# A change to a kernel

A Trainium2 kernel in Tile for eight cores. Each change is traced through the code before it is run; then its result is given, and at the end why.

## The inputs

From the reference program:

~~~python
kernel_name = 'mk_hybrid_d1_jaxref_r8_f5436a'
~~~

The reference program's inputs, by name, type and shape, before any split over the cores:

~~~text
L0_attn_a_x: bfloat16 [1, 2048, 256]
L0_attn_a_w_q: bfloat16 [256, 256]
L0_attn_a_w_k: bfloat16 [256, 256]
L0_attn_a_w_v: bfloat16 [256, 256]
L0_attn_a_w_o: bfloat16 [256, 256]
L0_attn_b_weight_qkv: bfloat16 [768, 256]
L0_attn_b_weight_out: bfloat16 [256, 256]
L0_ffn_SU_ug: bfloat16 [256]
L0_ffn_SU_dp: bfloat16 [1024]
L0_ffn_Wscale_ug: bfloat16 [2048]
L0_ffn_Wscale_dp: bfloat16 [256]
L0_ffn_W_up: bfloat16 [1024, 256]
L0_ffn_W_gate: bfloat16 [1024, 256]
L0_ffn_W_down: bfloat16 [256, 1024]
~~~

## The kernel

This version passes the check below.

~~~python
import numpy as np
import ml_dtypes
from contextlib import ExitStack
import concourse.bass as bass
import concourse.tile as tile
from concourse import mybir
bf = mybir.dt.bfloat16
f32 = mybir.dt.float32
ACT = mybir.ActivationFunctionType
OP = mybir.AluOpType
ET = mybir.EngineType
ALL = ("core_a", "core_b", "hbm")
GROUPS = [list(range(8))]
EPS = 1e-5
KW = 544
def input_shard_spec():
    return {
        "L0_ffn_W_up": (ALL, None),
        "L0_ffn_W_gate": (ALL, None),
        "L0_ffn_W_down": (ALL, None),
        "L0_ffn_Wscale_dp": (ALL,),
        "L0_attn_b_weight_out": (ALL, None),
    }
def _hadamard(n):
    h = np.array([[1.0]])
    while h.shape[0] < n:
        h = np.block([[h, h], [h, -h]])
    return h
def kernel(tc, ins, outs):
    nc = tc.nc
    out = outs[0]
    x = ins["L0_attn_a_x"]
    b16 = ml_dtypes.bfloat16
    ctab_np = np.zeros((128, 384 + 64), np.float32)
    ctab_np[:, 0:128] = np.eye(128)
    ctab_np[:, 128:256] = _hadamard(128)
    ctab_np[:, 256:384] = -_hadamard(128)
    for r in range(2):
        for i in range(16):
            ctab_np[64 * r + i, 384 + np.arange(4) * 16 + i] = 1.0
    ctab = nc.inline_tensor(ctab_np.astype(b16), name="ctab")
    m4_np = np.stack([((np.arange(128) // 16) % 4 == m) * 0.25 for m in range(4)], 1).astype(np.float32)
    m4tab = nc.inline_tensor(m4_np, name="m4tab")
    mt_np = np.zeros((8, 128, 128), np.float32)
    for c in range(8):
        for r in range(2):
            for i in range(16):
                mt_np[c, 64 * r + i, :] = np.where(8 * i + c - np.arange(128) >= 0, 0.0, -30000.0)
    mtab = nc.inline_tensor(mt_np.astype(b16), name="mtab")
    pid = nc.sync.partition_id()
    with ExitStack() as st:
        cp = st.enter_context(tc.sbuf_pool(name="cp", bufs=1))
        wp = st.enter_context(tc.sbuf_pool(name="wp", bufs=3))
        pps = st.enter_context(tc.psum_pool(name="pps", bufs=2))
        ppa = st.enter_context(tc.psum_pool(name="ppa", bufs=1))
        ppm = st.enter_context(tc.psum_pool(name="ppm", bufs=2))
        def mm_tile(shape, dtype=f32):
            return ppm.tile(shape, dtype, name="mm", tag="mm")
        ct = cp.tile([128, 448], bf, name="ct")
        m4 = cp.tile([128, 4], f32, name="m4")
        mT = cp.tile([128, 128], bf, name="mT")
        xo = cp.tile([128, 2, 256], bf, name="xo")
        xr = cp.tile([128, 256], bf, name="xr")
        xs = [cp.tile([128, 1 if g < 2 else 2, 256], bf, name="x%d" % g) for g in range(5)]
        wq = cp.tile([128, 2, 256], bf, name="wq")
        wk = cp.tile([128, 2, 256], bf, name="wk")
        wv = cp.tile([128, 2, 256], bf, name="wv")
        wo = cp.tile([128, 2, 256], bf, name="wo")
        def wview(name):
            return ins[name].rearrange("(c p) f -> p c f", p=128)
        nc.scalar.dma_start(out=xs[0][:], in_=x[0, 0:128, :].rearrange("(c p) d -> p c d", p=128))
        xov = x[0].rearrange("(h i e) d -> i h e d", h=2, e=8)
        nc.sync.dma_start(out=xo[:], in_=xov[:, :, bass.ds(pid, 1), :].rearrange("i h e d -> i h (e d)"))
        nc.scalar.dma_start(out=ct[:], in_=ctab[:, :])
        nc.scalar.dma_start(out=wk[:], in_=wview("L0_attn_a_w_k"))
        nc.sync.dma_start(out=wq[:], in_=wview("L0_attn_a_w_q"))
        nc.sync.dma_start(out=xs[1][:], in_=x[0, 128:256, :].rearrange("(c p) d -> p c d", p=128))
        nc.sync.dma_start(out=mT[:], in_=mtab[bass.ds(pid, 1), :, :].rearrange("e p f -> p (e f)"))
        nc.sync.dma_start(out=wv[:], in_=wview("L0_attn_a_w_v"))
        nc.sync.dma_start(out=xs[2][:], in_=x[0, 256:512, :].rearrange("(c p) d -> p c d", p=128))
        nc.sync.dma_start(out=xr[:], in_=x[0, 1024:2048, :].rearrange("(e p) d -> e p d", p=128)[bass.ds(pid, 1), :, :].rearrange("e p d -> p (e d)"))
        for g in range(3, 5):
            nc.sync.dma_start(out=xs[g][:], in_=x[0, 256 * (g - 1):256 * g, :].rearrange("(c p) d -> p c d", p=128))
        wu = cp.tile([128, 2, 256], bf, name="wu")
        wd = cp.tile([32, 1024], bf, name="wd")
        wob = cp.tile([32, 256], bf, name="wob")
        wvb = cp.tile([128, 2, 256], bf, name="wvb")
        wsc = cp.tile([128, 2], bf, name="wsc")
        wsd = cp.tile([32, 1], bf, name="wsd")
        su = cp.tile([128, 2], bf, name="su")
        sdp = cp.tile([128, 8], bf, name="sdp")
        nc.gpsimd.dma_start(out=m4[:], in_=m4tab[:, :])
        nc.sync.dma_start(out=wu[:, 0, :], in_=ins["L0_ffn_W_up"][:, :])
        nc.sync.dma_start(out=wu[:, 1, :], in_=ins["L0_ffn_W_gate"][:, :])
        nc.sync.dma_start(out=wd[:], in_=ins["L0_ffn_W_down"][:, :])
        nc.sync.dma_start(out=wob[:], in_=ins["L0_attn_b_weight_out"][:, :])
        nc.sync.dma_start(out=wvb[:], in_=ins["L0_attn_b_weight_qkv"].rearrange("(t c p) e -> t p c e", t=3, p=128)[2])
        with nc.allow_non_contiguous_dma(reason="small scale vectors"):
            nc.sync.dma_start(out=wsc[:], in_=ins["L0_ffn_Wscale_ug"].rearrange("(g c p) -> p g c", g=2, c=8)[:, :, bass.ds(pid, 1)].rearrange("p g c -> p (g c)"))
            nc.sync.dma_start(out=wsd[:], in_=ins["L0_ffn_Wscale_dp"].rearrange("(p f) -> p f", f=1))
            nc.sync.dma_start(out=su[:], in_=ins["L0_ffn_SU_ug"].rearrange("(c p) -> p c", p=128))
            nc.sync.dma_start(out=sdp[:], in_=ins["L0_ffn_SU_dp"].rearrange("(c p) -> p c", p=128))
        nc.sync.dma_start(out=wo[:], in_=wview("L0_attn_a_w_o"))
        ident = ct[:, 0:128]
        Hm = ct[:, 128:256]
        Hn = ct[:, 256:384]
        irep = ct[:, 384:448].rearrange("p (m q) -> p m q", m=4)
        nhalf = cp.tile([128, 4], f32, name="nhalf")
        warm = cp.tile([128, 512], bf, name="warm")
        every = cp.tile([128, 8, 832], bf, name="every")
        kvl = [cp.tile([128, KW], bf, name="kv%d" % j) for j in range(8)]
        kvs = cp.tile([128, KW], bf, name="kvs")
        kvr = cp.tile([128, 8 * KW], bf, name="kvr")
        qm = [cp.tile([128, 4, 2, 128], bf, name="qm%d" % h) for h in range(2)]
        og = [cp.tile([128, 8, 256], bf, name="og%d" % b) for b in range(2)]
        def kt(j, r, hg):
            if j < 8:
                return kvl[j][64 * r:64 * r + 64, hg * 128:(hg + 1) * 128]
            o = (j - 8) * KW
            return kvr[64 * r:64 * r + 64, o + hg * 128:o + (hg + 1) * 128]
        def vaug(j, h):
            t, o = (kvl[j], 0) if j < 8 else (kvr, (j - 8) * KW)
            return t[:, o + 256 + 17 * h:o + 288 + 17 * h]
        def ln_stats(src, mv):
            s6 = wp.tile([128, 6], f32, name="s6")
            nc.vector.bn_stats(s6[:], src)
            nc.vector.bn_aggr(mv, s6[:])
        def ln_rstd(mv, rs, n):
            ve = wp.tile([128, 4], f32, name="ve")
            nc.gpsimd.tensor_scalar(ve[:, 0:n], mv[:, 0:n, 1], EPS, 1.0, op0=OP.add, op1=OP.mult)
            nc.gpsimd.tensor_tensor(rs[:, 0:n], ve[:, 0:n], nhalf[:, 0:n], op=OP.pow)
        def norm_dve(dst, src, mv, rs, i):
            nc.vector.tensor_scalar(dst, src, mv[:, i, 0:1], rs[:, i:i + 1], op0=OP.subtract, op1=OP.mult)
        def transposes(src):
            pt = mm_tile([128, 2, 128], bf)
            for c in range(2):
                nc.tensor.transpose(pt[:, c, :], src[:, c * 128:(c + 1) * 128], ident)
            return pt
        def kv_mm(xnT):
            pk = mm_tile([128, 512])
            for hg in range(2):
                for c in range(2):
                    nc.tensor.matmul(pk[:, hg * 128:(hg + 1) * 128], lhsT=wk[:, c, hg * 128:(hg + 1) * 128], rhs=xnT[:, c, :], start=(c == 0), stop=(c == 1))
            for c in range(2):
                nc.tensor.matmul(pk[:, 256:512], lhsT=xnT[:, c, :], rhs=wv[:, c, :], start=(c == 0), stop=(c == 1))
            return pk
        acc = [ppa.tile([128, 4, 128], f32, name="acc%d" % b, tag="acc%d" % b) for b in range(2)]
        first = [[True] * 4, [True] * 4]
        def make_sets(b, j):
            n = 128 - max(0, 16 * (j - 8 * b))
            return [(b, j, (0,)), (b, j, (1,))] if n > 64 else [(b, j, (0, 1))]
        def emit_scores(s):
            b, j, hgs = s
            jd = j - 8 * b
            q0 = max(0, 16 * jd)
            n = 128 - q0
            ps = pps.tile([128, 2, 512], f32, name="ps", tag="ps")
            for hi, hg in enumerate(hgs):
                ov = [ps[:, r, hi * 4 * n:(hi + 1) * 4 * n].rearrange("p (m q) -> p m q", m=4) for r in range(2)]
                for r in range(2):
                    nc.tensor.matmul(ov[r], lhsT=kt(j, r, hg), rhs=qm[b][64 * r:64 * r + 64, :, hg, q0:128], start=True, stop=(jd < 0))
                if jd >= 0:
                    for r in range(2):
                        nc.tensor.matmul(ov[r][:, :, 0:16], lhsT=mT[64 * r:64 * r + 64, :], rhs=irep[64 * r:64 * r + 64, :, :], start=False, stop=True)
            w = len(hgs) * 4 * n
            pt = wp.tile([128, 2, 512], bf, name="pt", tag="pt", bufs=4)
            nc.scalar.activation(pt[:, :, 0:w], ps[:, :, 0:w], ACT.Exp)
            return pt
        def emit_pv(s, pt, last):
            b, j, hgs = s
            q0 = max(0, 16 * (j - 8 * b))
            n = 128 - q0
            for hi, hg in enumerate(hgs):
                for r in range(2):
                    for m in range(4):
                        h = hg * 8 + r * 4 + m
                        o = (hi * 4 + m) * n
                        nc.tensor.matmul(acc[b][32 * m:32 * m + 32, hg * 2 + r, q0:128], lhsT=vaug(j, h), rhs=pt[:, r, o:o + n],
                                         start=first[b][m], stop=last, skip_group_check=True, tile_position=(0, 32 * m))
                        first[b][m] = False
        done = set()
        xnk = {}
        def ones(dst):
            nc.gpsimd.memset(dst[:, 256:528].rearrange("p (h a) -> p h a", a=17)[:, :, 16:17], 1.0)
            nc.gpsimd.memset(dst[:, 528:KW], 1.0)
        def src_of(j):
            if j == "r":
                return xr[:]
            if j < 2:
                return xs[j][:, 0, :]
            return xs[2 + (j - 2) // 2][:, j % 2, :]
        def ln_chunks(js):
            n = len(js)
            mv = wp.tile([128, 2, 2], f32, name="mvp")
            rs = wp.tile([128, 2], f32, name="rsp")
            for i, j in enumerate(js):
                ln_stats(src_of(j), mv[:, i, :])
            ln_rstd(mv, rs, n)
            for i, j in enumerate(js):
                xn = wp.tile([128, 256], bf, name="xnk", bufs=4)
                nm = wp.tile([128, 1], f32, name="nmk")
                nc.gpsimd.tensor_scalar(nm[:], mv[:, i, 0:1], -1.0, 0.0, op0=OP.mult, op1=OP.add)
                nc.gpsimd.tensor_scalar(xn[:], src_of(j), nm[:], rs[:, i:i + 1], op0=OP.add, op1=OP.mult)
                xnk[j] = xn
        def chunk_T(j):
            pt = transposes(xnk[j])
            xnT = wp.tile([128, 2, 128], bf, name="xnTk")
            nc.vector.tensor_copy(xnT[:], pt[:])
            xnk[j] = xnT
        def v_evac(eng, dst, pk):
            eng(dst[:, 256:528].rearrange("p (h a) -> p h a", a=17)[:, :, 0:16], pk[:, 256:512].rearrange("p (h a) -> p h a", a=16))
        def chunk_KV(j):
            dst = kvs if j == "r" else kvl[j]
            pk = kv_mm(xnk[j])
            nc.vector.tensor_copy(dst[:, 0:256], pk[:, 0:256])
            v_evac(nc.vector.tensor_copy, dst, pk)
            done.add(j)
        def bcast(dst, src):
            with tc.collective(replica_groups=GROUPS, shared_outs=[dst], sems=1) as cc:
                (recv,) = cc.sems
                inc = cc.remote_dma_broadcast_einops(dst, src, remote_sem=recv, repeat="R p f -> S p R f")
                cc.wait_inc(recv, inc, acquire=[dst])
        def gen_chunks():
            chunk_T(1)
            yield
            chunk_KV(1)
            ln_chunks(("r", 4))
            yield
            chunk_T(2)
            yield
            chunk_KV(2)
            yield
            chunk_T("r")
            yield
            chunk_KV("r")
            bcast(kvr[:, 0:8 * KW].rearrange("p (r f) -> p r f", r=8), kvs[:])
            done.update(range(8, 16))
            yield
            chunk_T(3)
            ln_chunks((5, 6))
            yield
            chunk_KV(3)
            yield
            chunk_T(4)
            ln_chunks((7,))
            yield
            chunk_KV(4)
            yield
            for j in (5, 6, 7):
                chunk_T(j)
                yield
                chunk_KV(j)
                yield
        def q_ln(h):
            mv = wp.tile([128, 1, 2], f32, name="mvq")
            rs = wp.tile([128, 1], f32, name="rsq")
            ln_stats(xo[:, h, :], mv[:, 0, :])
            ln_rstd(mv, rs, 1)
            return mv, rs
        def q_mm(xnT):
            qp = mm_tile([128, 2, 128])
            for hg in range(2):
                for c in range(2):
                    nc.tensor.matmul(qp[:, hg, :], lhsT=wq[:, c, hg * 128:(hg + 1) * 128], rhs=xnT[:, c, :], start=(c == 0), stop=(c == 1))
            return qp
        def q_evac(h, m, qp, on_act):
            if on_act:
                nc.scalar.activation(qm[h][:, m, :, :], qp[:], ACT.Copy, scale=m4[:, m:m + 1])
            else:
                nc.vector.tensor_scalar(qm[h][:, m, :, :], qp[:], m4[:, m:m + 1], None, op0=OP.mult)
        def gen_weights():
            wsh = cp.tile([128, 832], bf, name="wsh")
            dg = wp.tile([128, 2, 128], bf, name="dg")
            wscf = wp.tile([128, 2], f32, name="wscf")
            nc.gpsimd.tensor_scalar(wscf[:], wsc[:], 1.0 / 16, 0.0, op0=OP.mult, op1=OP.add)
            for g in range(2):
                nc.gpsimd.tensor_scalar(dg[:, g, :], ident, wscf[:, g:g + 1], 0.0, op0=OP.mult, op1=OP.add)
            suf = wp.tile([128, 2], f32, name="suf")
            nc.gpsimd.tensor_scalar(suf[:], su[:], 1.0, 0.0, op0=OP.mult, op1=OP.add)
            dgd = wp.tile([32, 32], bf, name="dgd")
            wsdf = wp.tile([32, 1], f32, name="wsdf")
            nc.gpsimd.tensor_scalar(wsdf[:], wsd[:], 1.0 / 32, 0.0, op0=OP.mult, op1=OP.add)
            nc.gpsimd.tensor_scalar(dgd[:], ident[0:32, 0:32], wsdf[:, 0:1], 0.0, op0=OP.mult, op1=OP.add)
            yield
            pt = mm_tile([128, 2, 2, 128])
            for g in range(2):
                for hf in range(2):
                    nc.tensor.matmul(pt[:, g, hf, :], lhsT=wu[:, g, hf * 128:(hf + 1) * 128], rhs=dg[:, g, :], start=True, stop=True)
            T = wp.tile([128, 2, 2, 128], bf, name="Tug")
            nc.vector.tensor_copy(T[:], pt[:])
            yield
            ph = mm_tile([128, 2, 2, 128])
            for hf in range(2):
                nc.tensor.matmul(ph[:, :, hf, :], lhsT=Hm, rhs=T[:, :, 0, :], start=True, stop=False)
                nc.tensor.matmul(ph[:, :, hf, :], lhsT=(Hm if hf == 0 else Hn), rhs=T[:, :, 1, :], start=False, stop=True)
            wug = wsh[:, 0:512].rearrange("p (g h i) -> p g h i", g=2, h=2)
            for hf in range(2):
                nc.vector.tensor_scalar(wug[:, :, hf, :], ph[:, :, hf, :], suf[:, hf:hf + 1], None, op0=OP.mult)
            yield
            pd = mm_tile([128, 8, 32])
            for bb in range(8):
                nc.tensor.matmul(pd[:, bb, :], lhsT=wd[:, bb * 128:(bb + 1) * 128], rhs=dgd[:], start=True, stop=True)
            cur = wp.tile([128, 8, 32], f32, name="bf0")
            nc.vector.tensor_copy(cur[:], pd[:])
            yield
            for si, hh in enumerate((1, 2, 4)):
                nxt = wp.tile([128, 8, 32], bf if hh == 4 else f32, name="bfs%d" % si)
                cv = cur[:].rearrange("p (a t k) f -> p a t (k f)", t=2, k=hh)
                nv = nxt[:].rearrange("p (a t k) f -> p a t (k f)", t=2, k=hh)
                nc.gpsimd.tensor_tensor(nv[:, :, 0, :], cv[:, :, 0, :], cv[:, :, 1, :], op=OP.add)
                nc.gpsimd.tensor_tensor(nv[:, :, 1, :], cv[:, :, 0, :], cv[:, :, 1, :], op=OP.subtract)
                cur = nxt
            yield
            pw = mm_tile([128, 2, 32])
            for c in range(2):
                nc.tensor.matmul(pw[:, c, :], lhsT=wob[:, c * 128:(c + 1) * 128], rhs=ident[0:32, 0:32], start=True, stop=True)
            wobT = wp.tile([128, 2, 32], bf, name="wobT")
            nc.vector.tensor_copy(wobT[:], pw[:])
            yield
            pw2 = mm_tile([128, 2, 32])
            for eh in range(2):
                for c in range(2):
                    nc.tensor.matmul(pw2[:, eh, :], lhsT=wvb[:, c, eh * 128:(eh + 1) * 128], rhs=wobT[:, c, :], start=(c == 0), stop=(c == 1))
            nc.vector.tensor_copy(wsh[:, 768:832].rearrange("p (a o) -> p a o", a=2), pw2[:])
            yield
            pd2 = mm_tile([128, 8, 32])
            nc.tensor.matmul(pd2[:], lhsT=Hm, rhs=cur[:], start=True, stop=True)
            nc.vector.tensor_tensor(wsh[:, 512:768].rearrange("p (a o) -> p a o", a=8), pd2[:], sdp[:, :, None].broadcast_to([128, 8, 32]), op=OP.mult)
            yield
            bcast(every[:], wsh[:])
            done.add("w")
        def lnT(src):
            mv = wp.tile([128, 1, 2], f32, name="mvt")
            rs = wp.tile([128, 1], f32, name="rst")
            ln_stats(src[:], mv[:, 0, :])
            ln_rstd(mv, rs, 1)
            yield
            xn = wp.tile([128, 256], bf, name="xnt")
            norm_dve(xn[:], src[:], mv, rs, 0)
            yield
            pt = transposes(xn)
            xT = wp.tile([128, 2, 128], bf, name="xTt")
            nc.vector.tensor_copy(xT[:], pt[:])
            yield
            return xT
        def ffn(xin, dst, tail2):
            xT = yield from lnT(xin)
            a = wp.tile([128, 8, 128], bf, name="a_ffn")
            nu = 4 if tail2 else 2
            w = 8 // nu
            def gu(u):
                pg = mm_tile([128, 4, 128])
                pu = ppa.tile([128, 4, 128], f32, name="pu", tag="acc0") if not tail2 else mm_tile([128, 4, 128])
                for i in range(w):
                    for c in range(2):
                        nc.tensor.matmul(pg[:, i, :], lhsT=every[:, u * w + i, 256 + c * 128:256 + (c + 1) * 128], rhs=xT[:, c, :], start=(c == 0), stop=(c == 1))
                for i in range(w):
                    for c in range(2):
                        nc.tensor.matmul(pu[:, i, :], lhsT=every[:, u * w + i, c * 128:(c + 1) * 128], rhs=xT[:, c, :], start=(c == 0), stop=(c == 1))
                return pg, pu
            for u in range(nu):
                pg, pu = gu(u)
                th = wp.tile([128, 4, 128], f32, name="th")
                sg = wp.tile([128, 4, 128], f32, name="sg")
                nc.scalar.activation(th[:, 0:w, :], pg[:, 0:w, :], ACT.Tanh, scale=0.5)
                if not tail2:
                    yield
                nc.vector.scalar_tensor_tensor(sg[:, 0:w, :], th[:, 0:w, :], 1.0, pg[:, 0:w, :], op0=OP.add, op1=OP.mult)
                nc.vector.scalar_tensor_tensor(a[:, u * w:u * w + w, :], sg[:, 0:w, :], 0.5, pu[:, 0:w, :], op0=OP.mult, op1=OP.mult)
                yield
            py = mm_tile([128, 256])
            for i in range(8):
                nc.tensor.matmul(py[:], lhsT=a[:, i, :], rhs=every[:, :, 512 + i * 32:512 + (i + 1) * 32], start=(i == 0), stop=(i == 7))
            nc.vector.tensor_tensor(dst[:], py[:], xin[:], op=OP.add)
            yield
        def gen_tail(b):
            t2 = b == 1
            oc = wp.tile([128, 4, 128], bf, name="oc")
            if t2:
                nc.vector.tensor_copy(oc[:, 0:2, :], acc[b][:, 0:2, :])
                nc.scalar.activation(oc[:, 2:4, :], acc[b][:, 2:4, :], ACT.Copy)
            else:
                nc.vector.tensor_copy(oc[:], acc[b][:])
            yield
            pt = mm_tile([128, 16, 32], bf)
            for s in range(4):
                nc.tensor.transpose(pt[:, 4 * s:4 * s + 4, :].rearrange("p a b -> p (a b)"), oc[:, s, :], ident)
            rec = wp.tile([128, 16], f32, name="rec")
            nc.vector.reciprocal(rec[:], pt[:, :, 16])
            on = wp.tile([128, 256], bf, name="on")
            nc.vector.tensor_tensor(on[:].rearrange("p (h d) -> p h d", d=16), pt[:, :, 0:16], rec[:, :, None].broadcast_to([128, 16, 16]), op=OP.mult)
            yield
            pt = transposes(on)
            onT = wp.tile([128, 2, 128], bf, name="onT")
            nc.vector.tensor_copy(onT[:], pt[:])
            yield
            py = mm_tile([128, 256])
            for c in range(2):
                nc.tensor.matmul(py[:], lhsT=onT[:, c, :], rhs=wo[:, c, :], start=(c == 0), stop=(c == 1))
            xa = wp.tile([128, 256], f32, name="xa")
            nc.vector.tensor_tensor(xa[:], py[:], xo[:, b, :], op=OP.add)
            yield
            xb = wp.tile([128, 256], f32, name="xb")
            yield from ffn(xa, xb, t2)
            xT = yield from lnT(xb)
            py = mm_tile([128, 256])
            for c in range(2):
                nc.tensor.matmul(py[:], lhsT=xT[:, c, :], rhs=every[:, :, 768 + c * 32:768 + (c + 1) * 32], start=(c == 0), stop=(c == 1))
            xc = wp.tile([128, 256], f32, name="xc")
            nc.vector.tensor_tensor(xc[:], py[:], xb[:], op=OP.add)
            yield
            xd = wp.tile([128, 256], bf, name="xd")
            yield from ffn(xc, xd, t2)
            bcast(og[b][:], xd[:])
            nc.sync.dma_start(out=out[0].rearrange("(h i e) d -> h i (e d)", h=2, e=8)[b], in_=og[b][:].rearrange("p e f -> p (e f)"))
        with tc.manual_schedule(engines={ET.PE, ET.Activation, ET.DVE, ET.Pool}):
            nc.vector.memset(warm[:], 0.0)
            nc.gpsimd.memset(nhalf[:], -0.5)
            for j in range(8):
                ones(kvl[j])
            ones(kvs)
            wps = mm_tile([128, 512])
            def warmup(n):
                for _ in range(n):
                    nc.tensor.matmul(wps[:], lhsT=warm[:, 0:128], rhs=warm[:], start=True, stop=True)
            warmup(9)
            mv0 = wp.tile([128, 1, 2], f32, name="mv0")
            rs0 = wp.tile([128, 1], f32, name="rs0")
            ln_stats(src_of(0), mv0[:, 0, :])
            ln_rstd(mv0, rs0, 1)
            mq0, rq0 = q_ln(0)
            xn0 = wp.tile([128, 256], bf, name="xn0")
            norm_dve(xn0[:], src_of(0), mv0, rs0, 0)
            xq = [wp.tile([128, 256], bf, name="xq%d" % h) for h in range(2)]
            mq1, rq1 = q_ln(1)
            norm_dve(xq[0][:], xo[:, 0, :], mq0, rq0, 0)
            pt0 = transposes(xn0)
            xT0 = wp.tile([128, 2, 128], bf, name="xT0")
            nc.vector.tensor_copy(xT0[:], pt0[:])
            ptq = transposes(xq[0])
            xTq = [wp.tile([128, 2, 128], bf, name="xTq%d" % h) for h in range(2)]
            nc.vector.tensor_copy(xTq[0][:], ptq[:])
            pk = kv_mm(xT0)
            nc.scalar.activation(kvl[0][:, 0:256], pk[:, 0:256], ACT.Copy)
            qp = q_mm(xTq[0])
            for m in range(4):
                q_evac(0, m, qp, m % 2 == 1)
            norm_dve(xq[1][:], xo[:, 1, :], mq1, rq1, 0)
            v_evac(nc.vector.tensor_copy, kvl[0], pk)
            done.update((0, "q0", "q1"))
            order = [(0, 0), (1, 0), (0, 1), (1, 1), (0, 2), (1, 2), (0, 3), (0, 4), (1, 3), (0, 5), (0, 6), (1, 4), (0, 7)]
            order += [(1, j) for j in range(5, 16)]
            sets = [s for o in order for s in make_sets(*o)]
            lastset = {b: max(i for i, s in enumerate(sets) if s[0] == b) for b in range(2)}
            bg = [gen_chunks()]
            pts = {}
            def run_bg():
                for g in list(bg):
                    try:
                        next(g)
                    except StopIteration:
                        bg.remove(g)
            def scores(i):
                need = {sets[i][1], "q%d" % sets[i][0]}
                while not need <= done:
                    run_bg()
                pts[i] = emit_scores(sets[i])
            scores(0)
            ptq = transposes(xq[1])
            nc.vector.tensor_copy(xTq[1][:], ptq[:])
            ln_chunks((1,))
            scores(1)
            qp = q_mm(xTq[1])
            for m in range(4):
                q_evac(1, m, qp, False)
            ln_chunks((2, 3))
            for i, s in enumerate(sets):
                if i + 2 < len(sets):
                    scores(i + 2)
                emit_pv(s, pts.pop(i), i == lastset[s[0]])
                run_bg()
                if i == 4:
                    bg.append(gen_weights())
                if i == lastset[0]:
                    bg.append(gen_tail(0))
            bg.append(gen_tail(1))
            while bg:
                run_bg()
~~~

## The check

Each version is built for the chip and then run in the instruction-level simulator with its race detector on. The run must end, and the outputs must be finite and agree with the reference within bounds. A version can fail by a data race, a semaphore race, a deadlock, NaN or inf, wrong values, a read of memory that it has not written, or a refusal by the build. The simulator fills memory that was never written with NaN and refuses most reads of bytes that still belong to an earlier tile. Tile gives a tile its slot at its first write; tiles of one tag take their slots in the order in which the code first writes them, while other ready work may be reordered; a deadlock over slots is found when the kernel is built. The race detector takes semaphore waits and drains, with what follows from them, as order. Queue order serves between TensorE's matmuls and transposes, except in the row-tile case below; on another engine it does not order a compute instruction's write after an earlier compute instruction's read, whatever the distance. It also counts as data races, when nothing orders them, two engines on one PSUM bank and 32-partition quadrant, reads included; two matmuls from different row tiles of one tiling mode into one bank and quadrant; and two Pool instructions in which different Q7 cores both read or both write the same 16 partitions, the cores being counted from each operand's start partition. A wait on an engine's compute instruction covers its earlier compute instructions. Most reads of SBUF or PSUM bytes last written under another tensor's name are refused, padding included.

## Change 1, to the kernel above

~~~diff
--- before.py
+++ after.py
@@ -121,6 +121,13 @@
         def vaug(j, h):
             t, o = (kvl[j], 0) if j < 8 else (kvr, (j - 8) * KW)
             return t[:, o + 256 + 17 * h:o + 288 + 17 * h]
+        cols = [0]
+        def mm(o, **kw):
+            cols[0] += int(np.prod(o.shape[1:]))
+            nc.tensor.matmul(o, **kw)
+        def tr(o, i, idn):
+            cols[0] += 128
+            nc.tensor.transpose(o, i, idn)
         def ln_stats(src, mv):
             s6 = wp.tile([128, 6], f32, name="s6")
             nc.vector.bn_stats(s6[:], src)
@@ -134,16 +141,14 @@
         def transposes(src):
             pt = mm_tile([128, 2, 128], bf)
             for c in range(2):
-                nc.tensor.transpose(pt[:, c, :], src[:, c * 128:(c + 1) * 128], ident)
+                tr(pt[:, c, :], src[:, c * 128:(c + 1) * 128], ident)
             return pt
-        def kv_mm(xnT):
-            pk = mm_tile([128, 512])
+        def kv_mm(xnT, pk, pv):
             for hg in range(2):
                 for c in range(2):
-                    nc.tensor.matmul(pk[:, hg * 128:(hg + 1) * 128], lhsT=wk[:, c, hg * 128:(hg + 1) * 128], rhs=xnT[:, c, :], start=(c == 0), stop=(c == 1))
+                    mm(pk[:, hg * 128:(hg + 1) * 128], lhsT=wk[:, c, hg * 128:(hg + 1) * 128], rhs=xnT[:, c, :], start=(c == 0), stop=(c == 1))
             for c in range(2):
-                nc.tensor.matmul(pk[:, 256:512], lhsT=xnT[:, c, :], rhs=wv[:, c, :], start=(c == 0), stop=(c == 1))
-            return pk
+                mm(pv, lhsT=xnT[:, c, :], rhs=wv[:, c, :], start=(c == 0), stop=(c == 1))
         acc = [ppa.tile([128, 4, 128], f32, name="acc%d" % b, tag="acc%d" % b) for b in range(2)]
         first = [[True] * 4, [True] * 4]
         def make_sets(b, j):
@@ -178,6 +183,13 @@
                         nc.tensor.matmul(acc[b][32 * m:32 * m + 32, hg * 2 + r, q0:128], lhsT=vaug(j, h), rhs=pt[:, r, o:o + n],
                                          start=first[b][m], stop=last, skip_group_check=True, tile_position=(0, 32 * m))
                         first[b][m] = False
+        def fill(s, n):
+            b, j, hgs = s
+            hg = hgs[-1]
+            n = min(n, 256) // 128
+            if n > 0:
+                nc.tensor.matmul(acc[b][0:32, hg * 2:hg * 2 + n, :], lhsT=warm[:, 0:32], rhs=warm[:, 0:n * 128], start=False, stop=False,
+                                 skip_group_check=True, tile_position=(0, 0))
         done = set()
         xnk = {}
         def ones(dst):
@@ -198,9 +210,7 @@
             ln_rstd(mv, rs, n)
             for i, j in enumerate(js):
                 xn = wp.tile([128, 256], bf, name="xnk", bufs=4)
-                nm = wp.tile([128, 1], f32, name="nmk")
-                nc.gpsimd.tensor_scalar(nm[:], mv[:, i, 0:1], -1.0, 0.0, op0=OP.mult, op1=OP.add)
-                nc.gpsimd.tensor_scalar(xn[:], src_of(j), nm[:], rs[:, i:i + 1], op0=OP.add, op1=OP.mult)
+                nc.gpsimd.tensor_scalar(xn[:], src_of(j), mv[:, i, 0:1], rs[:, i:i + 1], op0=OP.subtract, op1=OP.mult)
                 xnk[j] = xn
         def chunk_T(j):
             pt = transposes(xnk[j])
@@ -211,7 +221,8 @@
             eng(dst[:, 256:528].rearrange("p (h a) -> p h a", a=17)[:, :, 0:16], pk[:, 256:512].rearrange("p (h a) -> p h a", a=16))
         def chunk_KV(j):
             dst = kvs if j == "r" else kvl[j]
-            pk = kv_mm(xnk[j])
+            pk = mm_tile([128, 512])
+            kv_mm(xnk[j], pk[:, 0:256], pk[:, 256:512])
             nc.vector.tensor_copy(dst[:, 0:256], pk[:, 0:256])
             v_evac(nc.vector.tensor_copy, dst, pk)
             done.add(j)
@@ -257,17 +268,10 @@
             ln_stats(xo[:, h, :], mv[:, 0, :])
             ln_rstd(mv, rs, 1)
             return mv, rs
-        def q_mm(xnT):
-            qp = mm_tile([128, 2, 128])
+        def q_mm(xnT, outs_):
             for hg in range(2):
                 for c in range(2):
-                    nc.tensor.matmul(qp[:, hg, :], lhsT=wq[:, c, hg * 128:(hg + 1) * 128], rhs=xnT[:, c, :], start=(c == 0), stop=(c == 1))
-            return qp
-        def q_evac(h, m, qp, on_act):
-            if on_act:
-                nc.scalar.activation(qm[h][:, m, :, :], qp[:], ACT.Copy, scale=m4[:, m:m + 1])
-            else:
-                nc.vector.tensor_scalar(qm[h][:, m, :, :], qp[:], m4[:, m:m + 1], None, op0=OP.mult)
+                    mm(outs_[hg], lhsT=wq[:, c, hg * 128:(hg + 1) * 128], rhs=xnT[:, c, :], start=(c == 0), stop=(c == 1))
         def gen_weights():
             wsh = cp.tile([128, 832], bf, name="wsh")
             dg = wp.tile([128, 2, 128], bf, name="dg")
@@ -285,21 +289,21 @@
             pt = mm_tile([128, 2, 2, 128])
             for g in range(2):
                 for hf in range(2):
-                    nc.tensor.matmul(pt[:, g, hf, :], lhsT=wu[:, g, hf * 128:(hf + 1) * 128], rhs=dg[:, g, :], start=True, stop=True)
+                    mm(pt[:, g, hf, :], lhsT=wu[:, g, hf * 128:(hf + 1) * 128], rhs=dg[:, g, :], start=True, stop=True)
             T = wp.tile([128, 2, 2, 128], bf, name="Tug")
             nc.vector.tensor_copy(T[:], pt[:])
             yield
             ph = mm_tile([128, 2, 2, 128])
             for hf in range(2):
-                nc.tensor.matmul(ph[:, :, hf, :], lhsT=Hm, rhs=T[:, :, 0, :], start=True, stop=False)
-                nc.tensor.matmul(ph[:, :, hf, :], lhsT=(Hm if hf == 0 else Hn), rhs=T[:, :, 1, :], start=False, stop=True)
+                mm(ph[:, :, hf, :], lhsT=Hm, rhs=T[:, :, 0, :], start=True, stop=False)
+                mm(ph[:, :, hf, :], lhsT=(Hm if hf == 0 else Hn), rhs=T[:, :, 1, :], start=False, stop=True)
             wug = wsh[:, 0:512].rearrange("p (g h i) -> p g h i", g=2, h=2)
             for hf in range(2):
                 nc.vector.tensor_scalar(wug[:, :, hf, :], ph[:, :, hf, :], suf[:, hf:hf + 1], None, op0=OP.mult)
             yield
             pd = mm_tile([128, 8, 32])
             for bb in range(8):
-                nc.tensor.matmul(pd[:, bb, :], lhsT=wd[:, bb * 128:(bb + 1) * 128], rhs=dgd[:], start=True, stop=True)
+                mm(pd[:, bb, :], lhsT=wd[:, bb * 128:(bb + 1) * 128], rhs=dgd[:], start=True, stop=True)
             cur = wp.tile([128, 8, 32], f32, name="bf0")
             nc.vector.tensor_copy(cur[:], pd[:])
             yield
@@ -313,82 +317,118 @@
             yield
             pw = mm_tile([128, 2, 32])
             for c in range(2):
-                nc.tensor.matmul(pw[:, c, :], lhsT=wob[:, c * 128:(c + 1) * 128], rhs=ident[0:32, 0:32], start=True, stop=True)
+                mm(pw[:, c, :], lhsT=wob[:, c * 128:(c + 1) * 128], rhs=ident[0:32, 0:32], start=True, stop=True)
             wobT = wp.tile([128, 2, 32], bf, name="wobT")
             nc.vector.tensor_copy(wobT[:], pw[:])
             yield
             pw2 = mm_tile([128, 2, 32])
             for eh in range(2):
                 for c in range(2):
-                    nc.tensor.matmul(pw2[:, eh, :], lhsT=wvb[:, c, eh * 128:(eh + 1) * 128], rhs=wobT[:, c, :], start=(c == 0), stop=(c == 1))
+                    mm(pw2[:, eh, :], lhsT=wvb[:, c, eh * 128:(eh + 1) * 128], rhs=wobT[:, c, :], start=(c == 0), stop=(c == 1))
             nc.vector.tensor_copy(wsh[:, 768:832].rearrange("p (a o) -> p a o", a=2), pw2[:])
             yield
             pd2 = mm_tile([128, 8, 32])
-            nc.tensor.matmul(pd2[:], lhsT=Hm, rhs=cur[:], start=True, stop=True)
+            mm(pd2[:], lhsT=Hm, rhs=cur[:], start=True, stop=True)
             nc.vector.tensor_tensor(wsh[:, 512:768].rearrange("p (a o) -> p a o", a=8), pd2[:], sdp[:, :, None].broadcast_to([128, 8, 32]), op=OP.mult)
             yield
             bcast(every[:], wsh[:])
             done.add("w")
-        def lnT(src):
+        def keep(t2, n):
+            if t2:
+                for _ in range(n):
+                    mm(ftile[0][:], lhsT=warm[:, 0:128], rhs=warm[:], start=True, stop=True)
+        ftile = [None]
+        def lnT(src, t2, scale=True):
             mv = wp.tile([128, 1, 2], f32, name="mvt")
             rs = wp.tile([128, 1], f32, name="rst")
             ln_stats(src[:], mv[:, 0, :])
+            keep(t2, 3)
             ln_rstd(mv, rs, 1)
             yield
             xn = wp.tile([128, 256], bf, name="xnt")
-            norm_dve(xn[:], src[:], mv, rs, 0)
-            yield
-            pt = transposes(xn)
+            pt = mm_tile([128, 2, 128], bf)
             xT = wp.tile([128, 2, 128], bf, name="xTt")
-            nc.vector.tensor_copy(xT[:], pt[:])
-            yield
-            return xT
-        def ffn(xin, dst, tail2):
-            xT = yield from lnT(xin)
-            a = wp.tile([128, 8, 128], bf, name="a_ffn")
-            nu = 4 if tail2 else 2
-            w = 8 // nu
-            def gu(u):
-                pg = mm_tile([128, 4, 128])
-                pu = ppa.tile([128, 4, 128], f32, name="pu", tag="acc0") if not tail2 else mm_tile([128, 4, 128])
+            if not t2:
+                if scale:
+                    norm_dve(xn[:], src[:], mv, rs, 0)
+                else:
+                    nc.vector.tensor_scalar(xn[:], src[:], mv[:, 0, 0:1], None, op0=OP.subtract)
+                yield
+                for c in range(2):
+                    tr(pt[:, c, :], xn[:, c * 128:(c + 1) * 128], ident)
+                nc.vector.tensor_copy(xT[:], pt[:])
+            else:
+                for c in range(2):
+                    cs = slice(c * 128, (c + 1) * 128)
+                    if scale:
+                        norm_dve(xn[:, cs], src[:, cs], mv, rs, 0)
+                    else:
+                        nc.vector.tensor_scalar(xn[:, cs], src[:, cs], mv[:, 0, 0:1], None, op0=OP.subtract)
+                    tr(pt[:, c, :], xn[:, cs], ident)
+                nc.vector.tensor_copy(xT[:], pt[:])
+            yield
+            return xT, rs
+        def gu(pg, pu, u, w, xT):
+            for o, base in ((pg, 256), (pu, 0)):
                 for i in range(w):
                     for c in range(2):
-                        nc.tensor.matmul(pg[:, i, :], lhsT=every[:, u * w + i, 256 + c * 128:256 + (c + 1) * 128], rhs=xT[:, c, :], start=(c == 0), stop=(c == 1))
-                for i in range(w):
-                    for c in range(2):
-                        nc.tensor.matmul(pu[:, i, :], lhsT=every[:, u * w + i, c * 128:(c + 1) * 128], rhs=xT[:, c, :], start=(c == 0), stop=(c == 1))
-                return pg, pu
-            for u in range(nu):
-                pg, pu = gu(u)
-                th = wp.tile([128, 4, 128], f32, name="th")
-                sg = wp.tile([128, 4, 128], f32, name="sg")
-                nc.scalar.activation(th[:, 0:w, :], pg[:, 0:w, :], ACT.Tanh, scale=0.5)
-                if not tail2:
+                        mm(o[:, i, :], lhsT=every[:, u * w + i, base + c * 128:base + (c + 1) * 128], rhs=xT[:, c, :], start=(c == 0), stop=(c == 1))
+        def ffn(xin, dst, t2):
+            xT, _ = yield from lnT(xin, t2)
+            a = wp.tile([128, 8, 128], bf, name="a_ffn")
+            def down(i):
+                mm(py[:], lhsT=a[:, i, :], rhs=every[:, :, 512 + i * 32:512 + (i + 1) * 32], start=(i == 0), stop=(i == 7))
+            if not t2:
+                for u in range(2):
+                    pg = mm_tile([128, 4, 128])
+                    pu = ppa.tile([128, 4, 128], f32, name="pu", tag="acc0")
+                    gu(pg, pu, u, 4, xT)
+                    th = wp.tile([128, 4, 128], f32, name="th")
+                    sg = wp.tile([128, 4, 128], f32, name="sg")
+                    nc.scalar.activation(th[:], pg[:], ACT.Tanh, scale=0.5)
                     yield
-                nc.vector.scalar_tensor_tensor(sg[:, 0:w, :], th[:, 0:w, :], 1.0, pg[:, 0:w, :], op0=OP.add, op1=OP.mult)
-                nc.vector.scalar_tensor_tensor(a[:, u * w:u * w + w, :], sg[:, 0:w, :], 0.5, pu[:, 0:w, :], op0=OP.mult, op1=OP.mult)
-                yield
-            py = mm_tile([128, 256])
-            for i in range(8):
-                nc.tensor.matmul(py[:], lhsT=a[:, i, :], rhs=every[:, :, 512 + i * 32:512 + (i + 1) * 32], start=(i == 0), stop=(i == 7))
+                    nc.vector.scalar_tensor_tensor(sg[:], th[:], 1.0, pg[:], op0=OP.add, op1=OP.mult)
+                    nc.vector.scalar_tensor_tensor(a[:, u * 4:u * 4 + 4, :], sg[:], 0.5, pu[:], op0=OP.mult, op1=OP.mult)
+                    yield
+                py = mm_tile([128, 256])
+                for i in range(8):
+                    down(i)
+            else:
+                py = mm_tile([128, 256])
+                for u in range(4):
+                    if u % 2 == 0:
+                        ps = pps.tile([128, 2, 2, 2, 128], f32, name="ps", tag="ps")
+                    pg, pu = ps[:, u % 2, 0, :, :], ps[:, u % 2, 1, :, :]
+                    gu(pg, pu, u, 2, xT)
+                    sg = wp.tile([128, 2, 128], bf, name="sgs")
+                    nc.scalar.activation(sg[:], pg, ACT.Silu)
+                    nc.vector.tensor_tensor(a[:, u * 2:u * 2 + 2, :], sg[:], pu, op=OP.mult)
+                    if u > 0:
+                        down(2 * u - 2)
+                        down(2 * u - 1)
+                down(6)
+                down(7)
             nc.vector.tensor_tensor(dst[:], py[:], xin[:], op=OP.add)
             yield
         def gen_tail(b):
             t2 = b == 1
             oc = wp.tile([128, 4, 128], bf, name="oc")
             if t2:
-                nc.vector.tensor_copy(oc[:, 0:2, :], acc[b][:, 0:2, :])
-                nc.scalar.activation(oc[:, 2:4, :], acc[b][:, 2:4, :], ACT.Copy)
+                for s in range(2):
+                    nc.scalar.activation(oc[:, 2 * s:2 * s + 2, :], acc[b][:, 2 * s:2 * s + 2, :], ACT.Copy)
+                nc.scalar.activation(nhalf[:, 3:4], nhalf[:, 2:3], ACT.Silu)
+                ftile[0] = ppa.tile([128, 512], f32, name="fill", tag="acc0")
             else:
                 nc.vector.tensor_copy(oc[:], acc[b][:])
             yield
             pt = mm_tile([128, 16, 32], bf)
             for s in range(4):
-                nc.tensor.transpose(pt[:, 4 * s:4 * s + 4, :].rearrange("p a b -> p (a b)"), oc[:, s, :], ident)
+                tr(pt[:, 4 * s:4 * s + 4, :].rearrange("p a b -> p (a b)"), oc[:, s, :], ident)
             rec = wp.tile([128, 16], f32, name="rec")
             nc.vector.reciprocal(rec[:], pt[:, :, 16])
             on = wp.tile([128, 256], bf, name="on")
             nc.vector.tensor_tensor(on[:].rearrange("p (h d) -> p h d", d=16), pt[:, :, 0:16], rec[:, :, None].broadcast_to([128, 16, 16]), op=OP.mult)
+            keep(t2, 2)
             yield
             pt = transposes(on)
             onT = wp.tile([128, 2, 128], bf, name="onT")
@@ -396,18 +436,18 @@
             yield
             py = mm_tile([128, 256])
             for c in range(2):
-                nc.tensor.matmul(py[:], lhsT=onT[:, c, :], rhs=wo[:, c, :], start=(c == 0), stop=(c == 1))
+                mm(py[:], lhsT=onT[:, c, :], rhs=wo[:, c, :], start=(c == 0), stop=(c == 1))
             xa = wp.tile([128, 256], f32, name="xa")
             nc.vector.tensor_tensor(xa[:], py[:], xo[:, b, :], op=OP.add)
             yield
             xb = wp.tile([128, 256], f32, name="xb")
             yield from ffn(xa, xb, t2)
-            xT = yield from lnT(xb)
+            xT, rs = yield from lnT(xb, t2, scale=False)
             py = mm_tile([128, 256])
             for c in range(2):
-                nc.tensor.matmul(py[:], lhsT=xT[:, c, :], rhs=every[:, :, 768 + c * 32:768 + (c + 1) * 32], start=(c == 0), stop=(c == 1))
+                mm(py[:], lhsT=xT[:, c, :], rhs=every[:, :, 768 + c * 32:768 + (c + 1) * 32], start=(c == 0), stop=(c == 1))
             xc = wp.tile([128, 256], f32, name="xc")
-            nc.vector.tensor_tensor(xc[:], py[:], xb[:], op=OP.add)
+            nc.vector.scalar_tensor_tensor(xc[:], py[:], rs[:, 0:1], xb[:], op0=OP.mult, op1=OP.add)
             yield
             xd = wp.tile([128, 256], bf, name="xd")
             yield from ffn(xc, xd, t2)
@@ -422,8 +462,8 @@
             wps = mm_tile([128, 512])
             def warmup(n):
                 for _ in range(n):
-                    nc.tensor.matmul(wps[:], lhsT=warm[:, 0:128], rhs=warm[:], start=True, stop=True)
-            warmup(9)
+                    mm(wps[:], lhsT=warm[:, 0:128], rhs=warm[:], start=True, stop=True)
+            warmup(12)
             mv0 = wp.tile([128, 1, 2], f32, name="mv0")
             rs0 = wp.tile([128, 1], f32, name="rs0")
             ln_stats(src_of(0), mv0[:, 0, :])
@@ -433,21 +473,28 @@
             norm_dve(xn0[:], src_of(0), mv0, rs0, 0)
             xq = [wp.tile([128, 256], bf, name="xq%d" % h) for h in range(2)]
             mq1, rq1 = q_ln(1)
+            pt0 = transposes(xn0)
             norm_dve(xq[0][:], xo[:, 0, :], mq0, rq0, 0)
-            pt0 = transposes(xn0)
             xT0 = wp.tile([128, 2, 128], bf, name="xT0")
             nc.vector.tensor_copy(xT0[:], pt0[:])
             ptq = transposes(xq[0])
             xTq = [wp.tile([128, 2, 128], bf, name="xTq%d" % h) for h in range(2)]
+            norm_dve(xq[1][:], xo[:, 1, :], mq1, rq1, 0)
             nc.vector.tensor_copy(xTq[0][:], ptq[:])
-            pk = kv_mm(xT0)
-            nc.scalar.activation(kvl[0][:, 0:256], pk[:, 0:256], ACT.Copy)
-            qp = q_mm(xTq[0])
+            pkv = pps.tile([128, 2, 512], f32, name="ps", tag="ps")
+            kv_mm(xT0, pkv[:, 0, 0:256], pkv[:, 1, 0:256])
+            nc.scalar.activation(kvl[0][:, 0:256], pkv[:, 0, 0:256], ACT.Copy)
+            nc.scalar.activation(kvl[0][:, 256:528].rearrange("p (h a) -> p h a", a=17)[:, :, 0:16], pkv[:, 1, 0:256].rearrange("p (h a) -> p h a", a=16), ACT.Copy)
+            pq = pps.tile([128, 2, 512], f32, name="ps", tag="ps")
+            q_mm(xTq[0], [pq[:, hg, 0:128] for hg in range(2)])
+            ptq = transposes(xq[1])
+            ln_chunks((1,))
             for m in range(4):
-                q_evac(0, m, qp, m % 2 == 1)
-            norm_dve(xq[1][:], xo[:, 1, :], mq1, rq1, 0)
-            v_evac(nc.vector.tensor_copy, kvl[0], pk)
+                nc.vector.tensor_scalar(qm[0][:, m, 0, :], pq[:, 0, 0:128], m4[:, m:m + 1], None, op0=OP.mult)
+                nc.scalar.activation(qm[0][:, m, 1, :], pq[:, 1, 0:128], ACT.Copy, scale=m4[:, m:m + 1])
+            nc.vector.tensor_copy(xTq[1][:], ptq[:])
             done.update((0, "q0", "q1"))
+            warmup(5)
             order = [(0, 0), (1, 0), (0, 1), (1, 1), (0, 2), (1, 2), (0, 3), (0, 4), (1, 3), (0, 5), (0, 6), (1, 4), (0, 7)]
             order += [(1, j) for j in range(5, 16)]
             sets = [s for o in order for s in make_sets(*o)]
@@ -466,23 +513,26 @@
                     run_bg()
                 pts[i] = emit_scores(sets[i])
             scores(0)
-            ptq = transposes(xq[1])
-            nc.vector.tensor_copy(xTq[1][:], ptq[:])
-            ln_chunks((1,))
             scores(1)
-            qp = q_mm(xTq[1])
+            qp = mm_tile([128, 2, 128])
+            q_mm(xTq[1], [qp[:, hg, :] for hg in range(2)])
             for m in range(4):
-                q_evac(1, m, qp, False)
+                nc.vector.tensor_scalar(qm[1][:, m, :, :], qp[:], m4[:, m:m + 1], None, op0=OP.mult)
             ln_chunks((2, 3))
             for i, s in enumerate(sets):
                 if i + 2 < len(sets):
                     scores(i + 2)
+                cols[0] = 0
                 emit_pv(s, pts.pop(i), i == lastset[s[0]])
                 run_bg()
+                if i != lastset[s[0]]:
+                    fill(s, 384 - cols[0])
                 if i == 4:
                     bg.append(gen_weights())
                 if i == lastset[0]:
                     bg.append(gen_tail(0))
+            while bg:
+                run_bg()
             bg.append(gen_tail(1))
             while bg:
                 run_bg()
~~~

### Trace

1. Hunks in order.
   - `cols`, `mm` and `tr` wrap TensorE calls with a Python column counter.
   - `kv_mm` and `q_mm` now take their outputs as arguments.
   - `fill` adds matmuls into `acc[b][0:32, ...]` after some sets.
   - `ln_chunks` drops `nm` and uses a Pool subtract.
   - `keep` writes `ftile`, tag `acc0`.
   - `lnT` gets `t2` and `scale`, splits into halves for `t2`, and returns `rs`.
   - `ffn` for `t2` uses `ps` (tag `ps`, pool `pps`), Silu and interleaved `down`.
   - `gen_tail` copies `acc[1]` on ScalarE only, writes `nhalf[:, 3:4]`, and applies `rs` in `xc`.
   - The prologue uses `pkv` and `pq` from `pps`, moves norms and transposes, and adds `warmup(5)` on `wps`.
   - The loop adds `fill` and drains `bg` before the second tail.

2. PSUM space: `pps` has 2 slots of 2 banks (4096 bytes each), `ppa` has 2 banks, `ppm` has 2, which makes 8. The new `ps` of `[128, 2, 2, 2, 128]` f32 is 8·128·4 = 4096 bytes, and `ftile` is 2048. Neither raises a tag's maximum.

3. Does the late `warmup(5)` deadlock tag `mm`, which has two slots? `wps` takes one slot at `warmup(12)` and keeps it until `warmup(5)`. The first `pt0` transpose takes the other slot. `ptq` for `xq[0]` needs a slot, and the one that frees is `pt0`'s, after the DVE copy to `xT0`. That copy is issued before anything that needs `ptq`. The third tile, `ptq` for `xq[1]`, takes the same slot after the copy to `xTq[0]`. On DVE the order is `xT0` copy, `xq[1]` norm, `xTq[0]` copy; none waits on `warmup(5)`. Slots come from a free pool, so `wps` holding one does not stop the other rotating. PE order is transposes, `kv_mm`, `q_mm`, transposes, `warmup(5)`, which gives no cycle. `qp` for h=1 comes later, with both slots reclaimable.

4. Prologue banks. `pkv` bank 0 receives K in two groups run one after the other, and bank 1 receives V. ScalarE alone reads both. `pq` puts hg 0 in bank 0 and hg 1 in bank 1; DVE reads only bank 0 and ScalarE only bank 1, so they never share a bank. `qm[0][:, m, 0, :]` and `qm[0][:, m, 1, :]` together cover all of `qm[0]`. `scores(0)` takes the third `ps` tile after `pkv` is read; those reads were issued earlier.

5. `"q1"` enters `done` before `qm[1]` is written. Could a score read it early? `make_sets(0, 0)` has n = 128, so sets 0 and 1 are both b=0. Set 2, `(1, 0, (0,))`, is scored at i=0 inside the loop, after the `qm[1]` writes are traced. Tile then orders the read after them.

6. `fill` arithmetic. At i=0, s = `(0, 0, (0,))`. `emit_pv` starts quadrant 0 with `start=True` at m=0, then writes slices 0 and 1, all 128 columns. `fill` with n = 384 - cols gives 0, 1 or 2 slices; two slices cover indices 0:2, whose bits are set. `warm` is memset to zero, so 0 is added. For `(0, 0, (1,))`, hg = 1 and slices 2:4 have just been overwritten and set. A middle set such as `(0, 4, (0, 1))` uses hg = 1; slices 2:4 were fully written at j=0. With cols above 384, `n` is negative and nothing is issued. `start=False` clears no bits, so the other slices keep their partial sums.

7. Can `fill` touch `acc[b]` after its last PV or race a reader? The set counts are 2 for n > 64 and 1 otherwise, which puts `lastset[0]` at 21, and every later set has b=1. `i != lastset[s[0]]` skips both lasts. No reader exists before the tails. Stationary operand `warm[:, 0:32]` has K=128, the same row tile as `vaug`, at column tile 0 like m=0. The Trainium skill's page on PSUM sets the collision between different row tiles; here there is one, and queue order serves.

8. `ln_chunks`: the Pool `tensor_scalar` reads `mv[:, i, 0:1]` written by `bn_aggr`, and `rs` written by Pool `pow`. All operands start at partition 0, so each core keeps its own 16 partitions. (x - mean)·rs equals (x + (-mean))·rs.

9. `keep`: `ftile[0]` is made in `gen_tail(1)` before its first yield, so it is not None at the first `keep`. Its slot, `acc0`, was held by `acc[0]` and then by four `pu` tiles of tail 0. The added `while bg: run_bg()` completes tail 0 before tail 1 is appended, so all their readers are already traced. `ftile` is written and never read, which leaks nothing.

10. `lnT` for `t2`: transposes of halves 0 and 1 write the same bank of `pt`, while the DVE norms touch only SBUF, and the one copy of `pt` follows both. For the other tail `pt` is requested before a yield, but its slot comes at the first transpose.

11. `scale=False`: the stationary operand is the transposed centred row block, so output partitions are tokens. `rs[:, 0:1]` is one value per token, and py·rs + xb equals the former result because the product is linear. `rs` comes from tag `rst` with 3 slots and is read before the next `lnT` is traced.

12. `ffn` for `t2`: u=0 puts `pg` and `pu` in the two halves of bank 0 of `ps`; u=1 uses bank 1; u=2 takes the next slot. Does a `start` in `pu` clear something open? Each c=0, c=1 pair closes before the next starts, so no partial sum is lost. Does Silu read `pg` while PE writes `pu` in that bank? Both halves belong to one tile and `gu` traces all eight matmuls before the activation; Tile orders any same-bank pair of two engines within a tensor. DVE reads `pu` only after `sg`, which orders it after ScalarE. `down` runs 0,1 at u=1, 2,3 at u=2, 4,5 at u=3, then 6,7: `start` at 0, `stop` at 7, each `a` slice written beforehand. `py` sits in its own bank, so other starts leave its bits alone.

13. Silu is x·sigmoid(x), the same as 0.5·(1 + tanh(x/2))·x. `sg` in bf16 adds one rounding before `a`, itself bf16. The Trainium skill's ScalarE page lists Silu among the functions. The warming Silu writes `nhalf[:, 3:4]`; `ln_rstd` uses n of at most 2, so column 3 is never read, and column 2 was memset.

14. Weighing: the riskiest access is Silu's read of `pg` in the bank where PE has just written `pu`; the single tile `ps` and the trace order in `gu` close it. Next is `wps` held across three `mm` tiles, closed by the other slot's releases. No fault survives; remaining doubt is Silu's handling and bf16 bounds. The forecast is a pass.

Verdict before the run: it passes the check (chance of passing: 83 in 100).

### Result

The version passed the check.

## Why change 1 passed

A near version deadlocked:

~~~text
concourse.bass_interp.DeadlockException: Deadlock detected!
Tile pu_1397 (needed by I-1406, InstMatmult from kernel.py::127) is waiting for a slot of tag 'acc0' of pool 'ppa' (bufs=1); all of that tag's slots are held by fill_1355.
If the tiles on a line above must be live at the same time, raise bufs= for their tag or give some of them another tag.
Core 0, ins I-1407, InstMatmult from kernel.py::127 deadlocked waiting for instruction I-1406, InstMatmult from kernel.py::127 to start in instruction I-1407
Core 0, ins I-1408, InstMatmult from kernel.py::127 deadlocked waiting for instruction I-1407, InstMatmult from kernel.py::127 to start in instruction I-1408
[cut]
~~~

From that version to this one:

~~~diff
--- before.py
+++ after.py
@@ -532,4 +532,6 @@
                 if i == lastset[0]:
                     bg.append(gen_tail(0))
+            while bg:
+                run_bg()
             bg.append(gen_tail(1))
             while bg:
~~~

The place most easily broken is tag `acc0` of pool `ppa`, which has `bufs=1`. `acc[0]` holds its slot first, then four `pu` tiles of `gen_tail(0)` (two `ffn` calls, two values of `u`), then `ftile`. `keep` writes `ftile` in four calls, from the normalisation of the attention output in `gen_tail(1)` to the `lnT` of its second `ffn`, so its slot is not free until the last of those matmuls. No `pu` may therefore be first written between the first `keep` and the last.

The added `while bg:` / `run_bg()` before `bg.append(gen_tail(1))` ensures that: tail 0 ends before tail 1 allocates `ftile`.

In the near version the two generators shared `bg` and `run_bg` advanced them alternately. `fill_1355` got the slot while tail 0 still had at least one `pu` tile to write. The message says `pu_1397`, needed by matmul I-1406, waits for a slot of `acc0` held by `fill_1355`, with I-1407 stuck behind I-1406. The later `keep` matmuls, which the message does not name, are issued by the three `lnT` calls of tail 1; counted by the yields they come after the last `pu` of tail 0 in the TensorE order, so the slot could never be released. The deciding rule, from the message and the code, is that a single-slot tag cannot serve two tiles whose uses interleave in one engine's order. No program was produced, so nothing reached a chip.

The trace in hindsight. The forecast was right. Step 9 decided it: it counted `acc[0]` and four `pu` tiles on `acc0` and closed the reuse with the added drain, which the near version lacks. It put this as readers being already traced and did not spell out the deadlock; step 14 then ranked the Silu read as riskiest instead. The recounts of `lastset[0]` as 21, of eight PSUM banks and of eight matmuls per `gu` hold. The pass settles step 14's doubts about Silu and the bf16 `sg` for this check only.

To carry over. When a new tile reuses a single-slot tag inside one of several interleaved generators, check that every use of the tag's other tiles is emitted before its first write, or after its last use.
